# A change to a kernel

A Trainium2 kernel in raw Bass for eight cores. Each change is traced through the code before it is run; then its result is given, and at the end why.

## The inputs

From the reference program:

~~~python
kernel_name = 'mk_seq_postln_d1_jaxref_1024_6d8f92'
def setup_inputs(seed: int = 0):
    np.random.seed(seed)
    _w = jnp.asarray
    def _L0_attn_setup():
        import jax, jax.numpy as jnp
        import numpy as np
        import math
        B, S, DM, H = (4, 4096, 1024, 16)
        HD = DM // H
        key = jax.random.key(seed)
        ks = jax.random.split(key, 5)
        def xavier(k, shape):
            bound = math.sqrt(6.0 / (shape[0] + shape[1]))
            return jax.random.uniform(k, shape, jnp.float32, -bound, bound)
        return {'x': jax.random.normal(ks[0], (B, S, DM), jnp.float32), 'Wq': xavier(ks[1], (DM, DM)), 'Wk': xavier(ks[2], (DM, DM)), 'Wv': xavier(ks[3], (DM, DM)), 'Wfc': xavier(ks[4], (DM, DM))}
    _L0_attn_in = _L0_attn_setup()
    def _L0_ffn_setup():
        import jax, jax.numpy as jnp
        import numpy as np
        B, S, DIM = (4, 4096, 1024)
        BASE_COUPLING = 0.1
        NUM_CYCLES = 3
        def _gelu(x):
            return jax.nn.gelu(x, approximate=False)
        def _coupling_net(h, w1, b1, w2, b2, w3, b3, w4, b4):
            h = _gelu(h @ w1 + b1)
            h = _gelu(h @ w2 + b2)
            h = _gelu(h @ w3 + b3)
            return jax.nn.sigmoid(h @ w4 + b4)
        def _global_net(h, w1, b1, w2, b2, w3, b3):
            h = _gelu(h @ w1 + b1)
            h = _gelu(h @ w2 + b2)
            return jax.nn.sigmoid(h @ w3 + b3)
        def _twist(x):
            o_r, o_i, p_r, p_i = jnp.split(x, 4, axis=-1)
            return jnp.concatenate([p_r, -p_i, -o_r, o_i], axis=-1)
        key = jax.random.key(seed)
        ks = jax.random.split(key, 9)
        d = DIM
        def w(k, fan_in, fan_out):
            return jax.random.normal(k, (fan_in, fan_out), dtype=jnp.float32) / np.sqrt(fan_in).astype(np.float32)
        inp = {'x': jax.random.normal(ks[0], (B, S, d), dtype=jnp.float32)}
        cn_dims = [(d, d), (d, d // 2), (d // 2, d // 4), (d // 4, 1)]
        for i, (a, b) in enumerate(cn_dims):
            inp[f'cn_w{i + 1}'] = w(ks[1 + i], a, b)
            inp[f'cn_b{i + 1}'] = jnp.zeros((b,), dtype=jnp.float32)
        gc_dims = [(d, d // 2), (d // 2, d // 4), (d // 4, 1)]
        for i, (a, b) in enumerate(gc_dims):
            inp[f'gc_w{i + 1}'] = w(ks[5 + i], a, b)
            inp[f'gc_b{i + 1}'] = jnp.zeros((b,), dtype=jnp.float32)
        inp['adaptive_range'] = jnp.full((1,), 0.2, dtype=jnp.float32)
        return inp
    _L0_ffn_in = _L0_ffn_setup()
    _d = {
        "L0_attn_x": _L0_attn_in["x"],
        "L0_attn_Wq": _L0_attn_in["Wq"],
        "L0_attn_Wk": _L0_attn_in["Wk"],
        "L0_attn_Wv": _L0_attn_in["Wv"],
        "L0_attn_Wfc": _L0_attn_in["Wfc"],
        "L0_ffn_cn_w1": _L0_ffn_in["cn_w1"],
        "L0_ffn_cn_b1": _L0_ffn_in["cn_b1"],
        "L0_ffn_cn_w2": _L0_ffn_in["cn_w2"],
        "L0_ffn_cn_b2": _L0_ffn_in["cn_b2"],
        "L0_ffn_cn_w3": _L0_ffn_in["cn_w3"],
        "L0_ffn_cn_b3": _L0_ffn_in["cn_b3"],
        "L0_ffn_cn_w4": _L0_ffn_in["cn_w4"],
        "L0_ffn_cn_b4": _L0_ffn_in["cn_b4"],
        "L0_ffn_gc_w1": _L0_ffn_in["gc_w1"],
        "L0_ffn_gc_b1": _L0_ffn_in["gc_b1"],
        "L0_ffn_gc_w2": _L0_ffn_in["gc_w2"],
        "L0_ffn_gc_b2": _L0_ffn_in["gc_b2"],
        "L0_ffn_gc_w3": _L0_ffn_in["gc_w3"],
        "L0_ffn_gc_b3": _L0_ffn_in["gc_b3"],
        "L0_ffn_adaptive_range": _L0_ffn_in["adaptive_range"],
    }
    _x0 = _d["L0_attn_x"]
    _d["L0_attn_x"] = jax.random.normal(jax.random.fold_in(jax.random.key(seed), 1), (16, 2048, 1024), dtype=_x0.dtype)
    del _x0
    return _d
~~~

## The kernel

This version passes the check below. Parts that the changes do not touch are left out, as marked.

~~~python
import numpy as np
from contextlib import ExitStack
import concourse.bass as bass
import concourse.mybir as mybir
from concourse.bass_utils import run_bass_kernel_spmd
F32 = mybir.dt.float32
BF16 = mybir.dt.bfloat16
AF = mybir.ActivationFunctionType
ALU = mybir.AluOpType
AX = mybir.AxisListType
NCORES = 8
NTOK = 4096
D = 1024
NB = 8
NU = 128
NT = 32
LN_EPS = 1e-5
NEG = -1.0e30
LAG_S = 18
LAG_T = 19
LAG_FC = 23
LAG_X = 25
NSLOT = 151
QKV_ORD = {0: 0, 1: 1, 2: 2, 4: 3, 5: 4, 6: 5, 8: 6, 9: 7, 10: 8, 12: 9, 13: 10, 14: 11}
F_FIRST = {0: 2, 1: 1, 2: 1}
DENSE = []
SLOT_D = [[] for _ in range(NSLOT)]
IDX = {}
def add_dense(kind, a, c, slot=None):
    IDX[(kind, a, c)] = len(DENSE)
    if slot is not None:
        SLOT_D[slot].append(len(DENSE))
    DENSE.append((kind, a, c))
def plan():
    f = 0
    for t in range(NSLOT):
        p, r = t % 16, t // 16
        if t >= LAG_FC and (t - LAG_FC) % 4 == 0 and (t - LAG_FC) // 4 < NT:
            j = (t - LAG_FC) // 4
            add_dense("FC", j, 0, t)
            add_dense("FC", j, 1, t)
        elif r < NB and p in QKV_ORD:
            for ch in (2 * QKV_ORD[p], 2 * QKV_ORD[p] + 1):
                add_dense("VQK"[ch // 8], r, ch % 8, t)
        elif r == NB and p in QKV_ORD:
            for _ in range(F_FIRST[p % 4]):
                add_dense("YZ"[f // 8], 0, f % 8, t)
                f += 1
    for n in range(1, NB):
        for f in range(16):
            add_dense("YZ"[f // 8], n, f % 8)
plan()
N_ATT_DENSE = IDX[("Y", 1, 0)]
EVN, ADDN, BANK, PREV = [], [], [], []
# ... lines 55 to 62 left out
def build_nc():
    nc = bass.Bass("TRN2", target_bir_lowering=False)
    es = ExitStack()
    def din(name, shape):
        return nc.dram_tensor(name, shape, F32, kind="ExternalInput")
    dxT = din("xT", [NB, 128, 4096])
    dxr = din("xr", [NTOK, D])
    dwq, dwk, dwv, dwfc = (din(n, [128, 8192]) for n in ("wq", "wk", "wv", "wfc"))
# ... lines 71 to 81 left out
    dout = nc.dram_tensor("out", [NTOK, D], F32, kind="ExternalOutput")
    sD_ = nc.dram_tensor("s_scr", [NT, 128, D], F32, kind="Internal")
    x1D = nc.dram_tensor("x1_scr", [NT, 128, D], BF16, kind="Internal")
    gD = nc.dram_tensor("g_scr", [NB, 1536], F32, kind="Internal")
    vD = nc.dram_tensor("v_scr", [2, 512, D], BF16, kind="Internal")
    BASE = (nc.sbuf_base + 63) // 64 * 64
    def at(name, cols, dtype, o):
        t = nc.alloc_sbuf_tensor_at(name, [128, cols], dtype, offset=BASE + o)
        assert BASE + o + cols * mybir.dt.size(dtype) <= nc.sbuf_top, name
        return t
    wq = at("wq", 8192, BF16, 0)
    wk = at("wk", 8192, BF16, 16384)
    wv = at("wv", 8192, BF16, 32768)
    wfc = at("wfc", 8192, BF16, 49152)
    xT = [at("xT%d" % i, 4096, BF16, 65536 + 8192 * i) for i in range(2)]
    Qs = at("Qs", 4096, BF16, 81920)
    Ks = at("Ks", 4096, BF16, 90112)
    QX = at("QX", 8192, BF16, 98304)
    KX = at("KX", 8192, BF16, 114688)
    V2 = [at("V2%d" % i, 4160, BF16, 131072 + 8320 * i) for i in range(2)]
    attT = at("attT", 4096, BF16, 164096)
    Pe = [at("Pe%d" % i, 512, BF16, 172288 + 1024 * i) for i in range(3)]
    Pn = [at("Pn%d" % i, 512, BF16, 175360 + 1024 * i) for i in range(2)]
    PT = [at("PT%d" % i, 512, BF16, 177408 + 1024 * i) for i in range(2)]
    ident = at("ident_sb", 128, BF16, 179456)
    nm = at("nm", 12, F32, 179712)
    ls = at("ls", 12, F32, 179776)
    rl = at("rl", 12, F32, 179840)
    xr = [at("xr%d" % i, 1024, F32, 180480 + 4096 * i) for i in range(2)]
# ... lines 111 to 113 left out
    Vs = [at("Vs%d" % i, 1024, BF16, 205056 + 2048 * i) for i in range(2)]
# ... lines 115 to 135 left out
    G = [at("G%d" % i, 1536, F32, 49152 + 6144 * i) for i in range(2)]
# ... lines 137 to 139 left out
    def col(name, cols, dtype):
        t = at(name, cols, dtype, co[0])
        co[0] += (cols * mybir.dt.size(dtype) + 31) // 32 * 32
        return t
# ... lines 144 to 156 left out
    def bank(name):
        return es.enter_context(nc.psum_tensor(name, [128, 512], F32))
    S = [bank("S0"), bank("S1")]
    TB = bank("T")
    AVB = bank("AV")
    XB = bank("X")
    DB = [bank("D0"), bank("D1"), bank("D2")]
# ... lines 164 to 167 left out
    def sem(name):
        return es.enter_context(nc.semaphore(name))
    def sems(name, k):
        return [sem(name + str(i)) for i in range(k)]
    sDN, sS, sT, sAV, sX, sL2, sL3, sL4, sGP = (
        sem(n) for n in ("sDN", "sS", "sT", "sAV", "sX", "sL2", "sL3", "sL4", "sGP"))
    sEXP, sEV, sPT, sAVe, sXe, sHA, sHB, sH2, sH3, sTH, sFA, sGA = (
        sem(n) for n in ("sEXP", "sEV", "sPT", "sAVe", "sXe", "sHA", "sHB", "sH2", "sH3",
                         "sTH", "sFA", "sGA"))
    sNM, sRC, sNORM, sAVo, sADD, sBN, sAG, sXB, sRED, sG, sM, sV, sA, sFN, sCO, sWN, sGC, sMB, sB = (
        sem(n) for n in ("sNM", "sRC", "sNORM", "sAVo", "sADD", "sBN", "sAG", "sXB", "sRED",
                         "sG", "sM", "sV", "sA", "sFN", "sCO", "sWN", "sGC", "sMB", "sB"))
    sRS, sCF, sPAD = sem("sRS"), sem("sCF"), sem("sPAD")
    dXT, dWA, dQK, dVs, dVl = sems("dXT", 2), sems("dWA", 4), sems("dQK", 2), sems("dVs", 2), sems("dVl", 2)
    dXR, dSst, dX1, dX1L = sems("dXR", 2), sems("dSst", 2), sems("dX1", 2), sems("dX1L", 2)
    dSL, dO = sems("dSL", 3), sems("dO", 3)
    dMK, dID, dPK, dW1, dW2, dG, dGs = (sem(n) for n in ("dMK", "dID", "dPK", "dW1", "dW2", "dG", "dGs"))
    B1C, B2C, B3C, GB1, GB2 = 0, 8, 12, 15, 19
    def tensor_program(te):
        def scores(u):
            b, uu = divmod(u, 16)
            if u == 0:
                te.wait_ge(dMK, 32)
            if uu % 8 == 0:
                te.wait_ge(dQK[uu // 8], 64 * (b + 1))
            if u >= 2:
                te.wait_ge(sEXP, u - 1)
            for g in range(4):
                o = (uu // 8) * 4096 + (uu % 8) * 4 + g
                mm = te.matmul(S[u % 2][:, g * 128:(g + 1) * 128],
                               bass.AP(QX, o, [[8192, 72], [32, 128]]),
                               bass.AP(KX, o, [[8192, 72], [32, 128]]),
                               start=True, stop=True)
            mm.then_inc(sS, 1)
        def transposes(u):
            te.wait_ge(sNORM, u + 1)
            if u == 0:
                te.wait_ge(dID, 16)
            else:
                te.wait_ge(sPT, u)
            for g in range(4):
                mm = te.transpose(TBh[:, g * 128:(g + 1) * 128],
                                  Pn[u % 2][:, g * 128:(g + 1) * 128], ident[:, :])
            mm.then_inc(sT, 1)
        def weighted_sum(u):
            b, uu = divmod(u, 16)
            if u == 0:
                te.wait_ge(sPAD, 1)
            if uu == 0:
                te.wait_ge(dVl[b % 2], 256 * (b // 2 + 1))
            te.wait_ge(sPT, u + 1)
            if u >= 1:
                te.wait_ge(sAVe, u)
                te.wait_ge(sAVo, u)
            for g in range(4):
                mm = te.matmul(AVB[:, g * 128:(g + 1) * 128],
                               V2[b % 2][:, (uu * 4 + g) * 64:(uu * 4 + g) * 64 + 128],
                               PT[u % 2][:, g * 128:(g + 1) * 128],
                               start=True, stop=True)
            mm.then_inc(sAV, 1)
        def x1_transposes(j):
            te.wait_ge(sXB, j + 1)
            if j >= 1:
                te.wait_ge(sXe, j)
            for k in range(8):
                mm = te.transpose(XBh[:, k * 128:(k + 1) * 128],
                                  x1b[j % 2][:, k * 128:(k + 1) * 128], ident[:, :])
            mm.then_inc(sX, 1)
        def dense(i):
            kind, a, c = DENSE[i]
            if PREV[i] is not None:
                te.wait_ge(sEV, EVN[PREV[i]])
                if ADDN[PREV[i]]:
                    te.wait_ge(sADD, ADDN[PREV[i]])
            if c == 0:
                if kind == "V":
                    te.wait_ge(dXT[a % 2], 16 * (a // 2 + 1))
                if kind in "VQK" and a == 0:
                    te.wait_ge(dWA["VQK".index(kind)], 16)
                if kind == "FC":
                    if a == 0:
                        te.wait_ge(dWA[3], 16)
                    te.wait_ge(sAVe, 4 * a + 4)
                    te.wait_ge(sAVo, 4 * a + 4)
                if kind == "Y":
                    te.wait_ge(dX1L[a % 2], 64 * (a // 2 + 1))
                    if a == 0:
                        te.wait_ge(dW1, 16)
                if kind == "Z" and a == 0:
                    te.wait_ge(sWN, 1)
            out = DB[BANK[i]][:, :]
            for k in range(8):
                if kind == "V":
                    l = xT[a % 2][:, k * 512 + (c // 2) * 128: k * 512 + (c // 2) * 128 + 128]
                    r = wv[:, k * 1024 + (c % 2) * 512: k * 1024 + (c % 2) * 512 + 512]
                elif kind == "FC":
                    l = attT[:, (a % 4) * 1024 + k * 128: (a % 4) * 1024 + k * 128 + 128]
                    r = wfc[:, k * 1024 + c * 512: k * 1024 + c * 512 + 512]
                else:
                    if kind == "Z" and k < 4:
                        l = w1n[:, k * 1024 + c * 128: k * 1024 + c * 128 + 128]
# ... lines 269 to 273 left out
                mm = te.matmul(out, l, r, start=(k == 0), stop=(k == 7))
            mm.then_inc(sDN, 1)
        def layer2(q, ks):
            n, c = divmod(q, 3)
            if ks[0] == 0:
                if q == 0:
                    te.wait_ge(sEXP, NU)
                    te.wait_ge(sPT, NU)
                    te.wait_ge(sAVe, NU)
                    te.wait_ge(sAVo, NU)
                    te.wait_ge(dW2, 96)
                else:
# ... lines 286 to 299 left out
        def layer3(q):
            if q == 0:
                te.wait_ge(sXe, NT)
                te.wait_ge(sEV, EVN[N_ATT_DENSE - 1])
                te.wait_ge(sADD, 2 * NT)
            else:
# ... lines 306 to 312 left out
        def layer4(q):
            te.wait_ge(sH3, 2 * q + 2)
            for k in range(2):
                mm = te.matmul(XB[:, :], w4[:, k * 128:(k + 1) * 128], h3[:, k * 512:(k + 1) * 512],
                               start=(k == 0), stop=(k == 1))
            mm.then_inc(sL4, 1)
        def global1():
            te.wait_ge(sGC, 1)
            te.wait_ge(sH2, 4)
            for m in range(4):
                for k in range(8):
                    mm = te.matmul(S[0][:, m * 2: m * 2 + 2], gw1[:, k * 512 + m * 128: k * 512 + m * 128 + 128],
                                   gc[:, k * 2: k * 2 + 2], start=(k == 0), stop=(k == 7))
            mm.then_inc(sGP, 1)
        def global2():
            te.wait_ge(sGA, 1)
            for m in range(2):
                for k in range(4):
                    mm = te.matmul(S[1][:, m * 2: m * 2 + 2], gw2[:, k * 256 + m * 128: k * 256 + m * 128 + 128],
                                   gh1[:, k * 2: k * 2 + 2], start=(k == 0), stop=(k == 3))
            mm.then_inc(sGP, 1)
        def global3():
            te.wait_ge(sGA, 2)
            for k in range(2):
                mm = te.matmul(TB[:, 0:2], gw3[:, k * 128:(k + 1) * 128], gh2[:, k * 2: k * 2 + 2],
                               start=(k == 0), stop=(k == 1))
            mm.then_inc(sGP, 1)
# ... lines 340 to 416 left out
            if n > 0:
                for i in f[5:6]:
                    dense(i)
    def scalar_program(a):
        def exps(u):
            a.wait_ge(sNM, u + 1)
            if u >= 3:
                a.wait_ge(sNORM, u - 2)
            for g in range(4):
                j = (u % 3) * 4 + g
                ins = a.activation(Pe[u % 3][:, g * 128:(g + 1) * 128], S[u % 2][:, g * 128:(g + 1) * 128],
                                   AF.Exp, bias=nm[:, j:j + 1], scale=1.0, accum_out=ls[:, j:j + 1])
            ins.then_inc(sEXP, 1)
        def evict(i):
            kind, b, c = DENSE[i]
            src = DB[BANK[i]][:, :]
            a.wait_ge(sDN, i + 1)
            if kind == "V":
                v = 4 * b + c // 2
                if v >= 2:
                    a.wait_ge(dVs[v % 2], 16 * (v // 2))
                a.activation(Vs[v % 2][:, (c % 2) * 512: (c % 2) * 512 + 512], src, AF.Copy).then_inc(sEV, 1)
            elif kind == "Q":
                if c == 0 and b >= 1:
                    a.wait_ge(dQK[1], 64 * b)
                a.activation(Qs[:, c * 512:(c + 1) * 512], src, AF.Copy, scale=0.125).then_inc(sEV, 1)
            elif kind == "K":
                a.activation(Ks[:, c * 512:(c + 1) * 512], src, AF.Copy).then_inc(sEV, 1)
            else:
                if b == 0 and kind == "Z":
                    a.wait_ge(dQK[1], 64 * NB)
                if b == 1:
                    a.wait_ge(sS, NU)
                if b >= 2:
                    a.wait_ge(sA, 16 * (b - 1))
                dst = (yY if kind == "Y" else zZ)[b % 2]
                a.activation(dst[:, c * 512:(c + 1) * 512], src, AF.Copy).then_inc(sEV, 1)
        def evict_pt(u):
            a.wait_ge(sT, u + 1)
            if u >= 2:
                a.wait_ge(sAV, u - 1)
            a.activation(PT[u % 2][:, :], TBh[:, 0:512], AF.Copy).then_inc(sPT, 1)
        def evict_even(u):
            j = u // 4
            a.wait_ge(sAV, u + 1)
            if u % 4 == 0 and j >= 4:
                a.wait_ge(sDN, IDX[("FC", j - 4, 1)] + 1)
            a.activation(bass.AP(attT, (j % 4) * 1024 + (u % 4) * 32, [[4096, 64], [8, 4], [128, 8], [1, 8]]),
                         bass.AP(AVB, 0, [[512, 64], [128, 4], [16, 8], [1, 8]]), AF.Copy).then_inc(sAVe, 1)
        def evict_x1(j):
            a.wait_ge(sX, j + 1)
            if j >= 2:
                a.wait_ge(sRED, j - 1)
                a.wait_ge(dX1[j % 2], 16 * (j // 2))
            a.activation(x1T[j % 2][:, :], XBh[:, :], AF.Copy).then_inc(sXe, 1)
        def gelu_first(n, k):
            q = 3 * n
            a.wait_ge(sEV, EVN[IDX[("Y", n, k)]])
            if q >= 2:
                a.wait_ge(sL2, q - 1)
            else:
                a.wait_ge(sAV, NU)
            a.activation(h1[q % 2][:, k * 512:(k + 1) * 512], yY[n % 2][:, k * 512:(k + 1) * 512],
                         AF.Gelu, bias=pk[:, B1C + k:B1C + k + 1]).then_inc(sHA, 1)
        def gelu_next(q, k):
            n, c = divmod(q, 3)
            u = 16 * n + 8 * (c - 1) + k
            a.wait_ge(sA, u + 1)
            if q >= 2:
                a.wait_ge(sL2, q - 1)
            src = A1[k] if c == 1 else tmp[k % 4]
            a.activation(h1[q % 2][:, k * 512:(k + 1) * 512], src[:, :], AF.Gelu, bias=pk[:, B1C + k:B1C + k + 1]).then_inc(sHB, 1)
        def gelu2(q):
            a.wait_ge(sL2, q + 1)
            if q >= 1:
                a.wait_ge(sL3, q)
            for m in range(4):
                a.activation(h2[:, m * 512:(m + 1) * 512], L2B[m][:, :], AF.Gelu,
                             bias=pk[:, B2C + m:B2C + m + 1]).then_inc(sH2, 1)
        def gelu3(q):
            a.wait_ge(sL3, q + 1)
            if q >= 1:
                a.wait_ge(sL4, q)
            for m in range(2):
                a.activation(h3[:, m * 512:(m + 1) * 512], L3B[m][:, :], AF.Gelu,
                             bias=pk[:, B3C + m:B3C + m + 1]).then_inc(sH3, 1)
        def tanh(q):
            a.wait_ge(sL4, q + 1)
            if q >= 1:
                a.wait_ge(sG, q)
            if q == 0:
                a.wait_ge(sCO, 1)
            a.activation(th[:, :], XB[:, :], AF.Tanh, bias=cc[:, 0:1], scale=0.5).then_inc(sTH, 1)
        def final_a(j):
            n, i = divmod(j, 4)
            cf = coef[n % 2]
            a.wait_ge(sCF, n + 1)
            a.wait_ge(dSL[j % 3], 16 * (j // 3 + 1))
            if j >= 3:
                a.wait_ge(dO[j % 3], 32 * (j // 3))
            a.activation(oT[j % 3][:, 0:512], sL[j % 3][:, 0:512], AF.Identity,
                         bias=cf[:, 12 + i:13 + i], scale=cf[:, i:i + 1])
            a.activation(oT[j % 3][:, 512:1024], sL[j % 3][:, 512:1024], AF.Identity,
                         bias=cf[:, 16 + i:17 + i], scale=cf[:, i:i + 1]).then_inc(sFA, 1)
        def gelu_global(out, src, w, colbase):
            for m in range(w):
                ins = a.activation(out[:, m * 2:m * 2 + 2], src[:, m * 2:m * 2 + 2], AF.Gelu,
                                   bias=pk[:, colbase + m:colbase + m + 1])
            ins.then_inc(sGA, 1)
        for t in range(NSLOT):
            u, ut = t - LAG_S, t - LAG_T
# ... lines 528 to 546 left out
        for n in range(NB):
# ... lines 548 to 559 left out
            else:
# ... lines 561 to 570 left out
                a.wait_ge(sGP, 3)
                a.activation(gth[:, :], TB[:, 0:2], AF.Tanh, bias=cc[:, 1:2], scale=0.5).then_inc(sGA, 1)
                f = f[4:]
            gelu_next(q + 1, 0)
# ... lines 575 to 651 left out
    def vector_program(v):
        def negmax(u):
            v.wait_ge(sS, u + 1)
            if u >= 3:
                v.wait_ge(sEXP, u - 2)
            j = (u % 3) * 4
            v.tensor_reduce(nm[:, j:j + 4], S[u % 2][:, :].rearrange("p (g t) -> p g t", g=4),
                            AX.X, ALU.max, negate=True).then_inc(sNM, 1)
        def normalise(u):
            j = (u % 3) * 4
            v.wait_ge(sEXP, u + 1)
            v.reciprocal(rl[:, j:j + 4], ls[:, j:j + 4]).then_inc(sRC, 1)
            v.wait_ge(sRC, u + 1)
            if u >= 2:
                v.wait_ge(sT, u - 1)
            v.tensor_tensor(Pn[u % 2][:, :].rearrange("p (g t) -> p g t", g=4),
                            Pe[u % 3][:, :].rearrange("p (g t) -> p g t", g=4),
                            bass.AP(rl, j, [[12, 128], [1, 4], [0, 128]]), ALU.mult).then_inc(sNORM, 1)
        def evict_odd(u):
            j = u // 4
            v.wait_ge(sAVe, u + 1)
            if u % 4 == 0 and j >= 4:
                v.wait_ge(sDN, IDX[("FC", j - 4, 1)] + 1)
            v.tensor_copy(bass.AP(attT, 64 * 4096 + (j % 4) * 1024 + (u % 4) * 32,
                                  [[4096, 64], [8, 4], [128, 8], [1, 8]]),
                          bass.AP(AVB, 8, [[512, 64], [128, 4], [16, 8], [1, 8]])).then_inc(sAVo, 1)
        def residual(i):
            _, j, h = DENSE[i]
            v.wait_ge(sDN, i + 1)
            if h == 0:
                v.wait_ge(dXR[j % 2], 16 * (j // 2 + 1))
                if j >= 2:
                    v.wait_ge(dSst[j % 2], 16 * (j // 2))
            v.tensor_tensor(sT_[j % 2][:, h * 512:(h + 1) * 512], DB[BANK[i]][:, :],
                            xr[j % 2][:, h * 512:(h + 1) * 512], ALU.add).then_inc(sADD, 1)
        def statistics(j):
            for h in range(2):
                v.wait_ge(sADD, 2 * j + 1 + h)
                v.bn_stats(st[:, j * 12 + h * 6: j * 12 + h * 6 + 6],
                           sT_[j % 2][:, h * 512:(h + 1) * 512]).then_inc(sBN, 1)
            v.wait_ge(sBN, 2 * j + 2)
            v.bn_aggr(ag[:, j * 2:j * 2 + 2], st[:, j * 12:j * 12 + 12]).then_inc(sAG, 1)
        def x1_bf(j):
            v.wait_ge(sRS, j + 1)
            if j >= 2:
                v.wait_ge(sX, j - 1)
            v.tensor_scalar(x1b[j % 2][:, :], sT_[j % 2][:, :], ag[:, j * 2:j * 2 + 1], rs[:, j:j + 1],
                            ALU.subtract, ALU.mult).then_inc(sXB, 1)
        def token_sum(j):
            v.wait_ge(sXe, j + 1)
            v.tensor_reduce(red[:, j * 8:j * 8 + 8], x1T[j % 2][:, :].rearrange("p (k t) -> p k t", k=8),
                            AX.X, ALU.add).then_inc(sRED, 1)
        def coupling(q):
            n, c = divmod(q, 3)
            v.wait_ge(sTH, q + 1)
            if n >= 2 and c == 0:
                v.wait_ge(dGs, 16 * (n - 1))
            v.tensor_scalar(G[n % 2][:, c * 512:(c + 1) * 512], th[:, :], cc[:, 3:4],
                            cc[:, 4 + n // 4:5 + n // 4], ALU.mult, ALU.add).then_inc(sG, 1)
        def cycle_two(n):
            g1 = G[n % 2][:, 0:512]
            y, z = yY[n % 2], zZ[n % 2]
            v.wait_ge(sG, 3 * n + 1)
            v.wait_ge(sEV, EVN[IDX[("Z", n, 7)]])
            if n >= 1:
                v.wait_ge(sHB, 16 * n)
# ... lines 718 to 758 left out
        def final_v(j):
            n, i = divmod(j, 4)
            cf = coef[n % 2]
            v.wait_ge(sFA, j + 1)
            o, s = oT[j % 3], sL[j % 3]
            v.scalar_tensor_tensor(o[:, 0:512], s[:, 512:1024], cf[:, 4 + i:5 + i], o[:, 0:512],
                                   ALU.mult, ALU.add)
            v.scalar_tensor_tensor(o[:, 512:1024], s[:, 0:512], cf[:, 8 + i:9 + i], o[:, 512:1024],
                                   ALU.mult, ALU.add).then_inc(sFN, 1)
# ... lines 768 to 770 left out
        v.tensor_scalar(cc[:, 2:3], pk[:, 22:23], 0.7, None, ALU.mult)
        v.tensor_scalar(cc[:, 3:4], pk[:, 22:23], 0.3, None, ALU.mult).then_inc(sCO, 1)
        for t in range(NSLOT):
            u, ut = t - LAG_S, t - LAG_T
            fc = SLOT_D[t] if (SLOT_D[t] and DENSE[SLOT_D[t][0]][0] == "FC") else []
            if 0 <= u < NU:
                negmax(u)
            for i in fc[:1]:
                residual(i)
            if 0 <= u < NU:
                normalise(u)
            if 0 <= ut < NU:
                evict_odd(ut)
            for i in fc[1:]:
                residual(i)
            if fc:
                statistics(DENSE[fc[0]][1])
            jx = t - LAG_FC - 1
            if jx >= 0 and jx % 4 == 0 and jx // 4 < NT:
                x1_bf(jx // 4)
            jr = t - LAG_X - 1
            if jr >= 0 and jr % 4 == 0 and jr // 4 < NT:
                token_sum(jr // 4)
            if t == 126:
                v.wait_ge(dW1, 16)
                v.wait_ge(sDN, IDX[("Q", NB - 1, 7)] + 1)
                v.tensor_scalar(w1n[:, :], w1[:, 4096:8192], -1.0, None, ALU.mult).then_inc(sWN, 1)
        v.wait_ge(sRED, NT)
        v.tensor_reduce(gsum[:, :], bass.AP(red, 0, [[NT * 8, 128], [128, 2], [1, 8], [8, 16]]),
                        AX.X, ALU.add).then_inc(sRED, 1)
        v.wait_ge(sRED, NT + 1)
        v.tensor_scalar(bass.AP(gc, 0, [[16, 128], [1, 2], [2, 8]]),
                        bass.AP(gsum, 0, [[16, 128], [8, 2], [1, 8]]),
                        1.0 / 2048.0, None, ALU.mult).then_inc(sGC, 1)
        v.wait_ge(sGA, 3)
        v.wait_ge(sCO, 1)
# ... lines 807 to 819 left out
                final_v(j)
        for i in range(4):
            final_v(4 * (NB - 1) + i)
    def gpsimd_program(g):
        def load_x(b):
            if b >= 2:
                g.wait_ge(sDN, IDX[("K", b - 2, 7)] + 1)
            g.dma_start(xT[b % 2][:, :], dxT.ap()[b]).then_inc(dXT[b % 2], 16)
        def rstd(j):
            g.wait_ge(sAG, j + 1)
            g.tensor_scalar(vt[:, 0:1], ag[:, j * 2 + 1:j * 2 + 2], LN_EPS, None, ALU.add)
            g.drain()
            g.tensor_tensor(rs[:, j:j + 1], vt[:, 0:1], mhalf[:, 0:1], ALU.pow).then_inc(sRS, 1)
        def coefficients(n):
# ... lines 834 to 836 left out
            def w(i):
                return ctmp[:, 4 * i:4 * i + 4]
            def stc(o):
                return bass.AP(st, 48 * n + o, [[NT * 12, 128], [12, 4]])
            def agc(o):
                return bass.AP(ag, 8 * n + o, [[NT * 2, 128], [2, 4]])
# ... lines 843 to 894 left out
            g.drain()
            g.tensor_tensor(w(30), w(28), w(25), ALU.add)
            g.tensor_tensor(cf[:, 16:20], w(29), w(25), ALU.subtract)
            g.drain()
            g.tensor_scalar(cf[:, 12:16], w(30), -1.0, None, ALU.mult).then_inc(sCF, 1)
        load_x(0)
        g.dma_start(wv[:, :], dwv.ap()).then_inc(dWA[0], 16)
        g.dma_start(wq[:, :], dwq.ap()).then_inc(dWA[1], 16)
        g.dma_start(wk[:, :], dwk.ap()).then_inc(dWA[2], 16)
        load_x(1)
        g.dma_start(QX[64:72, :], dmu.ap()).then_inc(dMK, 16)
        g.dma_start(KX[64:72, :], dmw.ap()).then_inc(dMK, 16)
        g.dma_start(ident[:, :], did.ap()).then_inc(dID, 16)
        g.dma_start(wfc[:, :], dwfc.ap()).then_inc(dWA[3], 16)
        g.memset(mhalf[:, :], -0.5)
        g.memset(V2[0][:, 4096:4160], 0.0)
        g.memset(V2[1][:, 4096:4160], 0.0).then_inc(sPAD, 1)
        g.drain()
        for t in range(NSLOT):
            if t % 16 == 0 and 2 <= t // 16 + 1 < NB:
                load_x(t // 16 + 1)
            if t == 118:
                g.wait_ge(sDN, IDX[("V", NB - 1, 7)] + 1)
                g.dma_start(w1[:, :], dw1.ap()).then_inc(dW1, 16)
            if t == 127:
                g.wait_ge(sDN, IDX[("K", NB - 1, 7)] + 1)
                g.dma_start(w2[:, :], dw2.ap()).then_inc(dW2, 16)
                g.dma_start(w3[:, :], dw3.ap()).then_inc(dW2, 16)
                g.dma_start(w4[:, :], dw4.ap()).then_inc(dW2, 16)
                g.dma_start(gw1[:, :], dgw1.ap()).then_inc(dW2, 16)
                g.dma_start(gw2[:, :], dgw2.ap()).then_inc(dW2, 16)
                g.dma_start(gw3[:, :], dgw3.ap()).then_inc(dW2, 16)
            jf = t - LAG_FC
            if jf >= 0 and jf % 4 == 0 and jf // 4 < NT:
# ... lines 929 to 931 left out
    def sync_program(s):
        def load_xr(j):
            if j >= 2:
                s.wait_ge(sADD, 2 * j - 2)
            s.dma_start(xr[j % 2][:, :], dxr.ap()[j * 128:(j + 1) * 128, :]).then_inc(dXR[j % 2], 16)
        def store_v(v):
            b, tt = divmod(v, 4)
            s.wait_ge(sEV, EVN[IDX[("V", b, 2 * tt + 1)]])
            if b >= 2 and tt == 0:
                s.wait_ge(dVl[b % 2], 256 * (b // 2))
            row = (b % 2) * 512 + (tt % 2) * 256 + (tt // 2) * 32
            s.dma_start(bass.AP(vD, row * D, [[64 * D, 4], [D, 32], [1, D]]), Vs[v % 2][:, :]
                        ).then_inc(dVs[v % 2], 16)
        def gather_v(b):
            s.wait_ge(dVs[0], 32 * (b + 1))
            s.wait_ge(dVs[1], 32 * (b + 1))
            if b >= 2:
                s.wait_ge(sAV, 16 * (b - 1))
            for h in range(16):
                s.dma_start(bass.AP(V2[b % 2], h * 8 * 4160, [[4160, 8], [64, 64], [1, 64]]),
                            bass.AP(vD, (b % 2) * 512 * D + h * 64, [[64 * D, 8], [D, 64], [1, 64]])
                            ).then_inc(dVl[b % 2], 16)
        def shuffle(src, dst, b, half):
            for par in range(2):
                s.dma_start(bass.AP(dst, half * 4096 + par * 256, [[8192, 64], [512, 8], [1, 256]]),
                            bass.AP(src, par * 64 * 4096 + half * 256, [[4096, 64], [512, 8], [1, 256]])
                            ).then_inc(dQK[half], 16)
        def load_x1(n):
            b = IDX[("Z", n - 2, 7)] if n >= 2 else IDX[("K", 6 + n, 7)]
            s.wait_ge(sDN, b + 1)
            s.wait_ge(dX1[0], 32 * (n + 1))
            s.wait_ge(dX1[1], 32 * (n + 1))
            for i in range(4):
                s.dma_start(bass.AP(xT[n % 2], i * 128, [[4096, 128], [512, 8], [1, 128]]),
                            bass.AP(x1D, (4 * n + i) * 128 * D, [[D, 128], [128, 8], [1, 128]])
                            ).then_inc(dX1L[n % 2], 16)
        def load_s(j):
            if j >= 3:
                s.wait_ge(sFN, j - 2)
            else:
                s.wait_ge(sXB, NT)
                s.wait_ge(dSst[0], 16 * (NT // 2))
                s.wait_ge(dSst[1], 16 * (NT // 2))
            s.dma_start(sL[j % 3][:, :], sD_.ap()[j]).then_inc(dSL[j % 3], 16)
        def store_out(j):
            s.wait_ge(sFN, j + 1)
            s.dma_start(dout.ap()[j * 128:(j + 1) * 128, 768:1024], oT[j % 3][:, 0:256]).then_inc(dO[j % 3], 16)
            s.dma_start(dout.ap()[j * 128:(j + 1) * 128, 0:768], oT[j % 3][:, 256:1024]).then_inc(dO[j % 3], 16)
        def gather_g(n):
            s.wait_ge(sG, 3 * n + 3)
            if n >= 2:
                s.wait_ge(sCF, n - 1)
            s.dma_start(gD.ap()[n:n + 1, :], G[n % 2][0:1, :]).then_inc(dGs, 16)
            s.wait_ge(dGs, 16 * (n + 1))
            s.dma_start(gcol[n % 2][:, :], bass.AP(gD, n * 1536, [[1, 128], [128, 12]]),
                        allow_slow_non_contiguous=True).then_inc(dG, 16)
        s.dma_start(pk[:, :], dpk.ap()).then_inc(dPK, 16)
        load_xr(0)
        load_xr(1)
        for t in range(NSLOT):
            p, b = t % 16, t // 16
            if b < NB and p in (1, 2, 4, 5):
                store_v(4 * b + (1, 2, 4, 5).index(p))
            if b < NB and p == 6:
                gather_v(b)
            if 1 <= b <= NB and p == 2:
                s.wait_ge(sS, 16 * (b - 1))
                shuffle(Qs, QX, b - 1, 1)
                shuffle(Ks, KX, b - 1, 1)
            if b < NB and p == 10:
                s.wait_ge(sEV, EVN[IDX[("Q", b, 7)]])
                if b >= 1:
                    s.wait_ge(sS, 16 * (b - 1) + 8)
                shuffle(Qs, QX, b, 0)
            if b < NB and p == 15:
                s.wait_ge(sEV, EVN[IDX[("K", b, 7)]])
                shuffle(Ks, KX, b, 0)
            jf = t - LAG_FC - 1
            if jf >= 0 and jf % 4 == 0 and jf // 4 < NT:
                j = jf // 4
                s.wait_ge(sADD, 2 * j + 2)
                s.dma_start(sD_.ap()[j], sT_[j % 2][:, :]).then_inc(dSst[j % 2], 16)
                if j + 2 < NT:
                    load_xr(j + 2)
            jx = t - LAG_X - 1
            if jx >= 0 and jx % 4 == 0 and jx // 4 < NT:
                j = jx // 4
                s.wait_ge(sXe, j + 1)
                s.dma_start(x1D.ap()[j], x1T[j % 2][:, :]).then_inc(dX1[j % 2], 16)
            if t == 113:
                load_x1(0)
# ... lines 1023 to 1051 left out
        def _(te):
            tensor_program(te)
        @block.scalar
        def _(a):
            scalar_program(a)
        @block.vector
        def _(v):
            vector_program(v)
        @block.gpsimd
        def _(g):
            gpsimd_program(g)
        @block.sync
        def _(s):
            sync_program(s)
    es.close()
    return nc
PERM = np.concatenate([np.arange(768, 1024), np.arange(0, 768)])
def kernel(**inputs):
    def f(name):
        return np.asarray(inputs[name], dtype=np.float32)
    def kmajor(w):
        k, n = w.shape
        return np.ascontiguousarray(w.reshape(k // 128, 128, n).transpose(1, 0, 2).reshape(128, -1))
    x = f("L0_attn_x")
    assert x.shape == (16, 2048, 1024)
    pk = np.zeros((128, 24), np.float32)
    pk[:, 0:8] = f("L0_ffn_cn_b1").reshape(8, 128).T
    pk[:, 8:12] = f("L0_ffn_cn_b2").reshape(4, 128).T
    pk[:, 12:14] = f("L0_ffn_cn_b3").reshape(2, 128).T
    pk[:, 14] = f("L0_ffn_cn_b4")[0]
    pk[:, 15:19] = f("L0_ffn_gc_b1").reshape(4, 128).T
    pk[:, 19:21] = f("L0_ffn_gc_b2").reshape(2, 128).T
    pk[:, 21] = f("L0_ffn_gc_b3")[0]
    pk[:, 22] = f("L0_ffn_adaptive_range")[0]
    same = np.arange(8)[:, None] == (np.arange(8192) % 256 // 32)[None, :]
    com = {
        "wq": kmajor(f("L0_attn_Wq").T), "wk": kmajor(f("L0_attn_Wk").T),
        "wv": kmajor(f("L0_attn_Wv").T), "wfc": kmajor(f("L0_attn_Wfc").T[:, PERM]),
        "w1": kmajor(f("L0_ffn_cn_w1")[PERM]), "w2": kmajor(f("L0_ffn_cn_w2")),
        "w3": kmajor(f("L0_ffn_cn_w3")), "w4": kmajor(np.repeat(f("L0_ffn_cn_w4"), 128, axis=1)),
        "gw1": kmajor(f("L0_ffn_gc_w1")[PERM]), "gw2": kmajor(f("L0_ffn_gc_w2")),
        "gw3": kmajor(np.repeat(f("L0_ffn_gc_w3"), 128, axis=1)),
        "pk": pk,
        "mu": same.astype(np.float32),
# ... lines 1096 to 1099 left out
    in_maps = []
    for c in range(NCORES):
        xc = x[2 * c: 2 * c + 2].reshape(NTOK, D)
        m = dict(com)
        m["xr"] = np.ascontiguousarray(xc[:, PERM])
        m["xT"] = np.ascontiguousarray(
            xc.reshape(NB, 2, 32, 8, 8, 128).transpose(0, 5, 4, 1, 3, 2).reshape(NB, 128, 4096))
        in_maps.append(m)
    res = run_bass_kernel_spmd(nc, in_maps, core_ids=list(range(NCORES)))
    out = np.empty((16, 2048, 1024), dtype=np.float32)
    for c in range(NCORES):
        out[2 * c: 2 * c + 2] = res.results[c]["out"].reshape(2, 2048, 1024)
    return out
~~~

## The check

Each version is built for the chip and then run in the instruction-level simulator with its race detector on. The run must end, and the outputs must be finite and agree with the reference within bounds. A version can fail by a data race, a semaphore race, a deadlock, NaN or inf, wrong values, a read of memory that it has not written, or a refusal by the build. The simulator fills memory that was never written with NaN and refuses most reads of bytes that still belong to an earlier tile. The race detector takes semaphore waits and drains, with what follows from them, as order. Queue order serves between TensorE's matmuls and transposes, except in the row-tile case below; on another engine it does not order a compute instruction's write after an earlier compute instruction's read, whatever the distance. It also counts as data races, when nothing orders them, two engines on one PSUM bank and 32-partition quadrant, reads included; two matmuls from different row tiles of one tiling mode into one bank and quadrant; and two Pool instructions in which different Q7 cores both read or both write the same 16 partitions, the cores being counted from each operand's start partition. A wait on an engine's compute instruction covers its earlier compute instructions. Most reads of SBUF or PSUM bytes last written under another tensor's name are refused, padding included.

## Change 1, to the kernel above

~~~diff
--- before.py
+++ after.py
@@ -16,7 +16,7 @@
 NT = 32
 LN_EPS = 1e-5
 NEG = -1.0e30
-LAG_S = 18
+LAG_S = 17
 LAG_T = 19
 LAG_FC = 23
 LAG_X = 25
@@ -41,7 +41,7 @@
             add_dense("FC", j, 1, t)
         elif r < NB and p in QKV_ORD:
             for ch in (2 * QKV_ORD[p], 2 * QKV_ORD[p] + 1):
-                add_dense("VQK"[ch // 8], r, ch % 8, t)
+                add_dense(("QKV" if r == 0 else "VQK")[ch // 8], r, ch % 8, t)
         elif r == NB and p in QKV_ORD:
             for _ in range(F_FIRST[p % 4]):
                 add_dense("YZ"[f // 8], 0, f % 8, t)
@@ -100,8 +100,8 @@
     KX = at("KX", 8192, BF16, 114688)
     V2 = [at("V2%d" % i, 4160, BF16, 131072 + 8320 * i) for i in range(2)]
     attT = at("attT", 4096, BF16, 164096)
-    Pe = [at("Pe%d" % i, 512, BF16, 172288 + 1024 * i) for i in range(3)]
-    Pn = [at("Pn%d" % i, 512, BF16, 175360 + 1024 * i) for i in range(2)]
+    Pe = [at("Pe%d" % i, 512, BF16, 172288 + 1024 * i) for i in range(2)]
+    Pn = [at("Pn%d" % i, 512, BF16, 174336 + 1024 * i) for i in range(3)]
     PT = [at("PT%d" % i, 512, BF16, 177408 + 1024 * i) for i in range(2)]
     ident = at("ident_sb", 128, BF16, 179456)
     nm = at("nm", 12, F32, 179712)
@@ -178,7 +178,8 @@
         sem(n) for n in ("sNM", "sRC", "sNORM", "sAVo", "sADD", "sBN", "sAG", "sXB", "sRED",
                          "sG", "sM", "sV", "sA", "sFN", "sCO", "sWN", "sGC", "sMB", "sB"))
     sRS, sCF, sPAD = sem("sRS"), sem("sCF"), sem("sPAD")
-    dXT, dWA, dQK, dVs, dVl = sems("dXT", 2), sems("dWA", 4), sems("dQK", 2), sems("dVs", 2), sems("dVl", 2)
+    dXT, dWQ, dWK, dWV, dWF = sems("dXT", 2), sems("dWQ", 4), sems("dWK", 4), sems("dWV", 2), sem("dWF")
+    dQK, dVs, dVl = sems("dQK", 2), sems("dVs", 2), sems("dVl", 2)
     dXR, dSst, dX1, dX1L = sems("dXR", 2), sems("dSst", 2), sems("dX1", 2), sems("dX1L", 2)
     dSL, dO = sems("dSL", 3), sems("dO", 3)
     dMK, dID, dPK, dW1, dW2, dG, dGs = (sem(n) for n in ("dMK", "dID", "dPK", "dW1", "dW2", "dG", "dGs"))
@@ -189,14 +190,14 @@
             if u == 0:
                 te.wait_ge(dMK, 32)
             if uu % 8 == 0:
-                te.wait_ge(dQK[uu // 8], 64 * (b + 1))
+                te.wait_ge(dQK[uu // 8], (96, 64)[uu // 8] * (b + 1))
             if u >= 2:
                 te.wait_ge(sEXP, u - 1)
             for g in range(4):
-                o = (uu // 8) * 4096 + (uu % 8) * 4 + g
+                o = uu * 512 + g
                 mm = te.matmul(S[u % 2][:, g * 128:(g + 1) * 128],
-                               bass.AP(QX, o, [[8192, 72], [32, 128]]),
-                               bass.AP(KX, o, [[8192, 72], [32, 128]]),
+                               bass.AP(QX, o, [[8192, 72], [4, 128]]),
+                               bass.AP(KX, o, [[8192, 72], [4, 128]]),
                                start=True, stop=True)
             mm.then_inc(sS, 1)
         def transposes(u):
@@ -207,7 +208,7 @@
                 te.wait_ge(sPT, u)
             for g in range(4):
                 mm = te.transpose(TBh[:, g * 128:(g + 1) * 128],
-                                  Pn[u % 2][:, g * 128:(g + 1) * 128], ident[:, :])
+                                  Pn[u % 3][:, g * 128:(g + 1) * 128], ident[:, :])
             mm.then_inc(sT, 1)
         def weighted_sum(u):
             b, uu = divmod(u, 16)
@@ -240,13 +241,11 @@
                 if ADDN[PREV[i]]:
                     te.wait_ge(sADD, ADDN[PREV[i]])
             if c == 0:
-                if kind == "V":
+                if kind == ("Q" if a == 0 else "V"):
                     te.wait_ge(dXT[a % 2], 16 * (a // 2 + 1))
-                if kind in "VQK" and a == 0:
-                    te.wait_ge(dWA["VQK".index(kind)], 16)
                 if kind == "FC":
                     if a == 0:
-                        te.wait_ge(dWA[3], 16)
+                        te.wait_ge(dWF, 16)
                     te.wait_ge(sAVe, 4 * a + 4)
                     te.wait_ge(sAVo, 4 * a + 4)
                 if kind == "Y":
@@ -255,6 +254,10 @@
                         te.wait_ge(dW1, 16)
                 if kind == "Z" and a == 0:
                     te.wait_ge(sWN, 1)
+            if a == 0 and kind in "QK" and c % 2 == 0:
+                te.wait_ge((dWQ if kind == "Q" else dWK)[c // 2], 16)
+            if a == 0 and kind == "V" and c < 2:
+                te.wait_ge(dWV[c], 16)
             out = DB[BANK[i]][:, :]
             for k in range(8):
                 if kind == "V":
@@ -420,11 +423,11 @@
     def scalar_program(a):
         def exps(u):
             a.wait_ge(sNM, u + 1)
-            if u >= 3:
-                a.wait_ge(sNORM, u - 2)
+            if u >= 2:
+                a.wait_ge(sNORM, u - 1)
             for g in range(4):
                 j = (u % 3) * 4 + g
-                ins = a.activation(Pe[u % 3][:, g * 128:(g + 1) * 128], S[u % 2][:, g * 128:(g + 1) * 128],
+                ins = a.activation(Pe[u % 2][:, g * 128:(g + 1) * 128], S[u % 2][:, g * 128:(g + 1) * 128],
                                    AF.Exp, bias=nm[:, j:j + 1], scale=1.0, accum_out=ls[:, j:j + 1])
             ins.then_inc(sEXP, 1)
         def evict(i):
@@ -434,14 +437,16 @@
             if kind == "V":
                 v = 4 * b + c // 2
                 if v >= 2:
-                    a.wait_ge(dVs[v % 2], 16 * (v // 2))
+                    a.wait_ge(dVs[v % 2], 64 * (v // 2))
                 a.activation(Vs[v % 2][:, (c % 2) * 512: (c % 2) * 512 + 512], src, AF.Copy).then_inc(sEV, 1)
             elif kind == "Q":
                 if c == 0 and b >= 1:
                     a.wait_ge(dQK[1], 64 * b)
-                a.activation(Qs[:, c * 512:(c + 1) * 512], src, AF.Copy, scale=0.125).then_inc(sEV, 1)
+                a.activation(bass.AP(Qs, c * 32, [[4096, 128], [256, 16], [1, 32]]),
+                             src.rearrange("p (u t) -> p u t", u=16), AF.Copy, scale=0.125).then_inc(sEV, 1)
             elif kind == "K":
-                a.activation(Ks[:, c * 512:(c + 1) * 512], src, AF.Copy).then_inc(sEV, 1)
+                a.activation(bass.AP(Ks, c * 32, [[4096, 128], [256, 16], [1, 32]]),
+                             src.rearrange("p (u t) -> p u t", u=16), AF.Copy).then_inc(sEV, 1)
             else:
                 if b == 0 and kind == "Z":
                     a.wait_ge(dQK[1], 64 * NB)
@@ -462,7 +467,7 @@
             if u % 4 == 0 and j >= 4:
                 a.wait_ge(sDN, IDX[("FC", j - 4, 1)] + 1)
             a.activation(bass.AP(attT, (j % 4) * 1024 + (u % 4) * 32, [[4096, 64], [8, 4], [128, 8], [1, 8]]),
-                         bass.AP(AVB, 0, [[512, 64], [128, 4], [16, 8], [1, 8]]), AF.Copy).then_inc(sAVe, 1)
+                         bass.AP(AVB, 0, [[512, 64], [128, 4], [8, 8], [1, 8]]), AF.Copy).then_inc(sAVe, 1)
         def evict_x1(j):
             a.wait_ge(sX, j + 1)
             if j >= 2:
@@ -662,10 +667,10 @@
             v.wait_ge(sEXP, u + 1)
             v.reciprocal(rl[:, j:j + 4], ls[:, j:j + 4]).then_inc(sRC, 1)
             v.wait_ge(sRC, u + 1)
-            if u >= 2:
-                v.wait_ge(sT, u - 1)
-            v.tensor_tensor(Pn[u % 2][:, :].rearrange("p (g t) -> p g t", g=4),
-                            Pe[u % 3][:, :].rearrange("p (g t) -> p g t", g=4),
+            if u >= 3:
+                v.wait_ge(sT, u - 2)
+            v.tensor_tensor(Pn[u % 3][:, :].rearrange("p (g t) -> p g t", g=4),
+                            Pe[u % 2][:, :].rearrange("p (g t) -> p g t", g=4),
                             bass.AP(rl, j, [[12, 128], [1, 4], [0, 128]]), ALU.mult).then_inc(sNORM, 1)
         def evict_odd(u):
             j = u // 4
@@ -674,7 +679,7 @@
                 v.wait_ge(sDN, IDX[("FC", j - 4, 1)] + 1)
             v.tensor_copy(bass.AP(attT, 64 * 4096 + (j % 4) * 1024 + (u % 4) * 32,
                                   [[4096, 64], [8, 4], [128, 8], [1, 8]]),
-                          bass.AP(AVB, 8, [[512, 64], [128, 4], [16, 8], [1, 8]])).then_inc(sAVo, 1)
+                          bass.AP(AVB, 64, [[512, 64], [128, 4], [8, 8], [1, 8]])).then_inc(sAVo, 1)
         def residual(i):
             _, j, h = DENSE[i]
             v.wait_ge(sDN, i + 1)
@@ -777,8 +782,8 @@
                 negmax(u)
             for i in fc[:1]:
                 residual(i)
-            if 0 <= u < NU:
-                normalise(u)
+            if 0 <= u - 1 < NU:
+                normalise(u - 1)
             if 0 <= ut < NU:
                 evict_odd(ut)
             for i in fc[1:]:
@@ -823,7 +828,7 @@
     def gpsimd_program(g):
         def load_x(b):
             if b >= 2:
-                g.wait_ge(sDN, IDX[("K", b - 2, 7)] + 1)
+                g.wait_ge(sDN, IDX[("V" if b == 2 else "K", b - 2, 7)] + 1)
             g.dma_start(xT[b % 2][:, :], dxT.ap()[b]).then_inc(dXT[b % 2], 16)
         def rstd(j):
             g.wait_ge(sAG, j + 1)
@@ -898,18 +903,25 @@
             g.drain()
             g.tensor_scalar(cf[:, 12:16], w(30), -1.0, None, ALU.mult).then_inc(sCF, 1)
         load_x(0)
-        g.dma_start(wv[:, :], dwv.ap()).then_inc(dWA[0], 16)
-        g.dma_start(wq[:, :], dwq.ap()).then_inc(dWA[1], 16)
-        g.dma_start(wk[:, :], dwk.ap()).then_inc(dWA[2], 16)
+        def load_columns(dst, src, c0, n, sm):
+            g.dma_start(bass.AP(dst, c0, [[8192, 128], [1024, 8], [1, n]]),
+                        bass.AP(src, c0, [[8192, 128], [1024, 8], [1, n]])).then_inc(sm, 16)
+        for c in range(4):
+            load_columns(wq, dwq, c * 256, 256, dWQ[c])
+        for c in range(4):
+            load_columns(wk, dwk, c * 256, 256, dWK[c])
+        for c in range(2):
+            load_columns(wv, dwv, c * 512, 512, dWV[c])
         load_x(1)
         g.dma_start(QX[64:72, :], dmu.ap()).then_inc(dMK, 16)
         g.dma_start(KX[64:72, :], dmw.ap()).then_inc(dMK, 16)
         g.dma_start(ident[:, :], did.ap()).then_inc(dID, 16)
-        g.dma_start(wfc[:, :], dwfc.ap()).then_inc(dWA[3], 16)
         g.memset(mhalf[:, :], -0.5)
         g.memset(V2[0][:, 4096:4160], 0.0)
         g.memset(V2[1][:, 4096:4160], 0.0).then_inc(sPAD, 1)
         g.drain()
+        g.wait_ge(sDN, IDX[("V", 0, 3)] + 1)
+        g.dma_start(wfc[:, :], dwfc.ap()).then_inc(dWF, 16)
         for t in range(NSLOT):
             if t % 16 == 0 and 2 <= t // 16 + 1 < NB:
                 load_x(t // 16 + 1)
@@ -939,22 +951,24 @@
             s.wait_ge(sEV, EVN[IDX[("V", b, 2 * tt + 1)]])
             if b >= 2 and tt == 0:
                 s.wait_ge(dVl[b % 2], 256 * (b // 2))
-            row = (b % 2) * 512 + (tt % 2) * 256 + (tt // 2) * 32
-            s.dma_start(bass.AP(vD, row * D, [[64 * D, 4], [D, 32], [1, D]]), Vs[v % 2][:, :]
-                        ).then_inc(dVs[v % 2], 16)
+            for i in range(4):
+                row = (b % 2) * 512 + (tt * 4 + i) * 4
+                s.dma_start(bass.AP(vD, row * D, [[64 * D, 8], [D, 4], [1, D]]),
+                            Vs[v % 2][i * 32:(i + 1) * 32, :]).then_inc(dVs[v % 2], 16)
         def gather_v(b):
-            s.wait_ge(dVs[0], 32 * (b + 1))
-            s.wait_ge(dVs[1], 32 * (b + 1))
+            s.wait_ge(dVs[0], 128 * (b + 1))
+            s.wait_ge(dVs[1], 128 * (b + 1))
             if b >= 2:
                 s.wait_ge(sAV, 16 * (b - 1))
             for h in range(16):
                 s.dma_start(bass.AP(V2[b % 2], h * 8 * 4160, [[4160, 8], [64, 64], [1, 64]]),
-                            bass.AP(vD, (b % 2) * 512 * D + h * 64, [[64 * D, 8], [D, 64], [1, 64]])
+                            bass.AP(vD, (b % 2) * 512 * D + (2 * (h % 8) + h // 8) * 64, [[64 * D, 8], [D, 64], [1, 64]])
                             ).then_inc(dVl[b % 2], 16)
-        def shuffle(src, dst, b, half):
+        def shuffle(src, dst, half, c0=0, nc_=8):
             for par in range(2):
-                s.dma_start(bass.AP(dst, half * 4096 + par * 256, [[8192, 64], [512, 8], [1, 256]]),
-                            bass.AP(src, par * 64 * 4096 + half * 256, [[4096, 64], [512, 8], [1, 256]])
+                s.dma_start(bass.AP(dst, half * 4096 + par * 256 + c0 * 32, [[8192, 64], [512, 8], [1, nc_ * 32]]),
+                            bass.AP(src, par * 64 * 4096 + half * 2048 + c0 * 32,
+                                    [[4096, 64], [256, 8], [1, nc_ * 32]])
                             ).then_inc(dQK[half], 16)
         def load_x1(n):
             b = IDX[("Z", n - 2, 7)] if n >= 2 else IDX[("K", 6 + n, 7)]
@@ -990,22 +1004,40 @@
         load_xr(1)
         for t in range(NSLOT):
             p, b = t % 16, t // 16
-            if b < NB and p in (1, 2, 4, 5):
+            if t == 6:
+                s.wait_ge(sEV, EVN[IDX[("Q", 0, 7)]])
+                shuffle(Qs, QX, 0)
+                shuffle(Qs, QX, 1)
+            if t == 10:
+                s.wait_ge(sEV, EVN[IDX[("K", 0, 7)]])
+                shuffle(Ks, KX, 0, 0, 4)
+                shuffle(Ks, KX, 0, 4, 4)
+                shuffle(Ks, KX, 1)
+            if t in (12, 13, 14, 15):
+                store_v(t - 12)
+            if t == 15:
+                gather_v(0)
+            if 1 <= b < NB and p in (1, 2, 4, 5):
                 store_v(4 * b + (1, 2, 4, 5).index(p))
-            if b < NB and p == 6:
+            if 1 <= b < NB and p == 6:
                 gather_v(b)
-            if 1 <= b <= NB and p == 2:
+            if 2 <= b <= NB and p == 2:
                 s.wait_ge(sS, 16 * (b - 1))
-                shuffle(Qs, QX, b - 1, 1)
-                shuffle(Ks, KX, b - 1, 1)
-            if b < NB and p == 10:
+                shuffle(Qs, QX, 1)
+                shuffle(Ks, KX, 1)
+            if 1 <= b < NB and p == 10:
                 s.wait_ge(sEV, EVN[IDX[("Q", b, 7)]])
                 if b >= 1:
                     s.wait_ge(sS, 16 * (b - 1) + 8)
-                shuffle(Qs, QX, b, 0)
-            if b < NB and p == 15:
+                shuffle(Qs, QX, 0)
+            if 1 <= b < NB and p == 13:
+                s.wait_ge(sEV, EVN[IDX[("K", b, 3)]])
+                if b >= 1:
+                    s.wait_ge(sS, 16 * (b - 1) + 8)
+                shuffle(Ks, KX, 0, 0, 4)
+            if 1 <= b < NB and p == 15:
                 s.wait_ge(sEV, EVN[IDX[("K", b, 7)]])
-                shuffle(Ks, KX, b, 0)
+                shuffle(Ks, KX, 0, 4, 4)
             jf = t - LAG_FC - 1
             if jf >= 0 and jf % 4 == 0 and jf // 4 < NT:
                 j = jf // 4
@@ -1083,7 +1115,7 @@
     pk[:, 19:21] = f("L0_ffn_gc_b2").reshape(2, 128).T
     pk[:, 21] = f("L0_ffn_gc_b3")[0]
     pk[:, 22] = f("L0_ffn_adaptive_range")[0]
-    same = np.arange(8)[:, None] == (np.arange(8192) % 256 // 32)[None, :]
+    same = np.arange(8)[:, None] == (np.arange(8192) % 32 // 4)[None, :]
     com = {
         "wq": kmajor(f("L0_attn_Wq").T), "wk": kmajor(f("L0_attn_Wk").T),
         "wv": kmajor(f("L0_attn_Wv").T), "wfc": kmajor(f("L0_attn_Wfc").T[:, PERM]),
@@ -1103,7 +1135,7 @@
         m = dict(com)
         m["xr"] = np.ascontiguousarray(xc[:, PERM])
         m["xT"] = np.ascontiguousarray(
-            xc.reshape(NB, 2, 32, 8, 8, 128).transpose(0, 5, 4, 1, 3, 2).reshape(NB, 128, 4096))
+            xc.reshape(NB, 16, 4, 8, 8, 128).transpose(0, 5, 4, 1, 3, 2).reshape(NB, 128, 4096))
         in_maps.append(m)
     res = run_bass_kernel_spmd(nc, in_maps, core_ids=list(range(NCORES)))
     out = np.empty((16, 2048, 1024), dtype=np.float32)
~~~

### Trace

1. The hunks in order.
 - `LAG_S` goes from 18 to 17.
 - Block 0's dense order becomes Q, K, V.
 - `Pe` has 2 buffers and `Pn` has 3.
 - `dWA` becomes `dWQ`/`dWK` (4 each), `dWV` (2) and `dWF`.
 - `scores` uses offset `uu * 512 + g`, step 4, and waits 96 or 64 on `dQK`.
 - `transposes` reads `Pn[u % 3]`; `dense` has new weight waits.
 - `exps` uses `Pe[u % 2]`; `evict` waits 64s on `dVs` and writes Qs/Ks strided.
 - `evict_even`/`evict_odd` read AVB with step 8; `normalise` now runs one slot after the `negmax` of its unit.
 - `load_x` and the weight loads change; wfc is loaded later.
 - `store_v` is four DMAs; `gather_v` permutes heads; `shuffle` is re-addressed and split; the sync schedule, mask and host xT layout change.

2. Host layout. `reshape(NB, 16, 4, 8, 8, 128).transpose(0, 5, 4, 1, 3, 2)` puts token a*32+g*8+t8 at column k*512 + a*32 + t8*4 + g. A Q chunk c therefore leaves PSUM column a*32+t8*4+g, on partitions of heads 2c and 2c+1. The evict splits it as u=16, t=32 into Qs column a*256 + c*32 + t8*4 + g. The last element is 15*256+224+31 = 4095, in range.

3. Shuffle addresses. The source is par*64 partitions, `half * 2048 + c0 * 32`, with eight steps of 256. The destination is half*4096 + uu8*512 + par*256 + c*32 + t8*4 + g. The largest column is 4096+256+7*512+255 = 8191. Partitions come from dim 0 on both SBUF sides, as the Trainium skill's DMA page requires. Scores at uu*512+g, step 4, meet row i = (par*8+c)*8 + t8. The mask `% 32 // 4` gives t8 at the same columns. `mw` lies among lines left out.

4. Does V use the same row order? `store_v` takes Vs partitions i*32..i*32+31, which are (t8, g) of a = tt*4+i, and writes DRAM row t8*64 + a*4 + g. Those are 8*4*1024 elements on both sides. `gather_v` places on partitions h*8+t8 the columns of head `2 * (h % 8) + h // 8`; with h = par*8+c this is 2c+par. Rows agree. V2 column (uu*4+g)*64 is the one that `weighted_sum` uses.

5. Output columns in AVB. Query i = par*64 + c*8 + t8, so even heads start at 0 and odd at 64 with step 8 over c. The highest read is 64+384+56+7 = 511. The attT destination is unchanged, with token (u%4)*32+8g+t8, the natural order.

6. Weights. `load_columns` fills columns c0..c0+n-1 of all eight k blocks. Q chunk c needs c*128..; `dWQ[c // 2]` at even c covers chunks c and c+1. V needs half c%2, and `dWV[0]`, `dWV[1]` are awaited at c = 0 and 1. The casts are issued from GpSimd, the engine that the Trainium skill's DMA page requires for a cast. xT[0] is awaited at Q c=0 for block 0. Its last reader is now V chunk 7, and `load_x(2)` waits on that; later blocks still end with K.
 Can the new GpSimd wait on V(0,3) block the tensor queue? Everything that block 0 and the first scores need (wq, wk, wv, x, masks, ident, `sPAD`) is issued above it. wfc is first needed at slot 23. It closes.

7. `dQK` counts. For half 0 of each block: Q 2 DMAs, K 2+2, times 16 = 96. Half 1: 64. Block 0: Q at slot 6, K at slot 10, no earlier contents. Block 1: Q at 26, K at 29 and 31, after `sS` ≥ 8, so scores 0..7 have read half 0 and the tensor queue has already passed its wait of 96; no later increment can meet that wait early. Half 1 of block 1 comes at slot 34 after `sS` ≥ 16. The last is slot 130, `sS` ≥ 112, total 512, matching `64 * NB`.

8. Rewriting Qs and Ks. At block 1, slot 21, Q evict waits `dQK[1]` ≥ 64, covering half 1 of both Q and K. What covers half 0? `exps(0)` falls at slot 17 and waits `sNM`, which follows `sS`, which follows `dQK[0]` ≥ 96. A middle block has the same margin of four slots. The scalar slot order itself is left out.
 The early K shuffle reads chunks 0..3 after K(b,3), while chunks 4..7 are still being evicted. The columns are a*256+0..127 against a*256+128..255: interleaved but disjoint bytes. No overlap.

9. `dVs`: `store_v` adds 64. Evict v=2 waits 64, after store 0; v=30 waits 960 = 15 stores. `gather_v` waits 128*(b+1) on each parity, two stores. Store 2 is issued only after an evict that had waited for store 0's full count, so counts do not mix. Block 0: sync stores at slots 12..15, V chunks at 10, 12, 13, 14, then gather. The scalar wait for v=2 at slot 13 needs the store at sync slot 12, which needs only chunks 0 and 1; no cycle.

10. Softmax buffers. Pe ends at 172288+2048 = 174336, Pn at 177408, where PT begins. `exps(u)` waits `sNORM` ≥ u-1, so normalise(u-2) has read Pe[u%2]. `normalise(u)` waits `sT` ≥ u-2, so transposes(u-3) has read Pn[u%3]. For rl and ls (index u%3), `sEXP` ≥ u+1 implies `sNORM` ≥ u-1, covering the reads of u-3. nm keeps `sEXP` ≥ u-2. Every reader changed modulus together.

11. Deadlock by the earlier scores? Vector slot t runs negmax(u), then normalise(u-1). `exps(u)` needs negmax(u) and normalise(u-2), from slot t-1. normalise(u-1) needs exps(u-1), from slot t-1. `transposes(t-19)` needs normalise(t-19), at vector slot t-1, as before. scores(u) needs exps(u-2). S banks: negmax(u+1) touches the other bank from exps(u), and scores(u+2) waits for exps(u). The last normalise(127) falls at slot 145 < 151. The tensor slot loop is left out.

12. Weighing. The address chain, semaphore totals and buffer rotations close on the printed lines. The riskiest new access is the partial K shuffle beside running evictions, closed by its disjoint columns and `EVN[IDX[("K", b, 3)]]`. Next comes Qs reuse against half-0 DMAs, closed through `sNM`, `sS` and the 96 wait. The left-out slot loops and `mw` remain the residual doubt. The forecast is a pass.

Verdict before the run: it passes the check (chance of passing: 86 in 100).

### Result

The version passed the check.

## Why change 1 passed

A near version failed with a data race:

~~~text
RaceCondition: Single-core race (core 0)
WRITE(xT0_47) without proper synchronization with prior op READ(xT0_47) which is PE instruction #169, but this WRITE is only synchronized with PE instructions through #160. The current op is SDMA packets on SWDGE queue 0 (qPoolDynamic) engines 0,1,2,3,4,5,6,7,8,9,10,11,12,13,14,15 (#16 on engine 0).
Prior Instruction I-335 :  PE Matmult out=[dt.float32@D0_set:[[512, 128], [1, 512]]] in=[dt.bfloat16@wv_45_set+512:[[8192, 128], [1, 512]], dt.bfloat16@xT0_47_set+256:[[4096, 128], [1, 128]]] start_tensor_calc=True stop_tensor_calc=False tile_size=(128, 128) tile_position=(0, 0) 
[cut]
~~~

From that version to this one:

~~~diff
--- before.py
+++ after.py
@@ -829,5 +829,5 @@
         def load_x(b):
             if b >= 2:
-                g.wait_ge(sDN, IDX[("K", b - 2, 7)] + 1)
+                g.wait_ge(sDN, IDX[("V" if b == 2 else "K", b - 2, 7)] + 1)
             g.dma_start(xT[b % 2][:, :], dxT.ap()[b]).then_inc(dXT[b % 2], 16)
         def rstd(j):
~~~

One place where the change breaks if a line is missed is the reload of `xT[0]`. The new `("QKV" if r == 0 else "VQK")` makes V the last reader of block 0's x: Q, K and V take dense indices 0-7, 8-15 and 16-23.

`load_x(2)` must therefore wait for `IDX[("V", 0, 7)] + 1` = 24. The line `("V" if b == 2 else "K", b - 2, 7)` asks for that; later blocks keep the order V, Q, K, so "K" stays right for them.

The near version asked for K(0,7), `sDN` ≥ 16. Its strongest wait before the load was then `IDX[("V", 0, 3)] + 1` = 20, put there for wfc. Twenty chunks of 8 matmuls are 160, the message's "only synchronized with PE instructions through #160". Its read #169 is matmul 21*8+1. With `wv` offset 512 and `xT0` offset 256 it is V(0,5), k = 0. The write is on qPoolDynamic.

The rule comes from the check and the message: a DMA write into SBUF needs a semaphore order after the last TensorE read. The DMA page adds that the wait is made by the issuing sequencer before dispatch. Waiting for 24 covers all 192 matmuls.

The trace in hindsight. Step 6 decided it: "Its last reader is now V chunk 7, and `load_x(2)` waits on that", the line whose absence fails the near version. The last step ranked the partial K shuffle as riskiest; the near version shows only that the x reload is one place where a lost line fails. Steps 3, 8, 11 and 12 named lines left out: `mw`, the scalar slot order and the tensor slot loop. The simulator's pass settles those doubts for the checker, not for the chip.

To carry over. When a change reorders the consumers of a double-buffered tile in one block only, recompute for that block which consumer is last and check that the reload's wait names it; an unrelated earlier wait on the same queue, here the one for wfc, may cover only part of the reads.
